# A change to a kernel

A Trainium2 kernel in Tile for eight cores. Each change is traced through the code before it is run; then its result is given, and at the end why.

## The inputs

From the reference program:

~~~python
kernel_name = 'mk_xattn_ffn_d2_seqx_r8_5f8f22'
~~~

The reference program's inputs, by name, type and shape, before any split over the cores:

~~~text
x: bfloat16 [8, 256, 128]
ctx_1024: bfloat16 [8, 256, 128]
L0_xattn_wq_w: bfloat16 [128, 1024]
L0_xattn_wq_b: bfloat16 [1024]
L0_xattn_wk_w: bfloat16 [128, 1024]
L0_xattn_wk_b: bfloat16 [1024]
L0_xattn_wv_w: bfloat16 [128, 1024]
L0_xattn_wv_b: bfloat16 [1024]
L0_xattn_mk: bfloat16 [1, 128, 1024]
L0_xattn_mv: bfloat16 [1, 128, 1024]
L0_xattn_wo_w: bfloat16 [1024, 128]
L0_xattn_wo_b: bfloat16 [128]
L0_ffn_router_w: bfloat16 [128, 8]
L0_ffn_router_b: bfloat16 [8]
L0_ffn_w1: bfloat16 [8, 128, 1024]
L0_ffn_w2: bfloat16 [8, 512, 128]
L1_xattn_Wq: bfloat16 [128, 128]
L1_xattn_bq: bfloat16 [128]
L1_xattn_Wk: bfloat16 [128, 128]
L1_xattn_bk: bfloat16 [128]
L1_xattn_Wv: bfloat16 [128, 128]
L1_xattn_bv: bfloat16 [128]
L1_xattn_Wo: bfloat16 [128, 128]
L1_xattn_bo: bfloat16 [128]
L1_ffn_W1: bfloat16 [8, 128, 512]
L1_ffn_b1: bfloat16 [8, 512]
L1_ffn_W2: bfloat16 [8, 512, 128]
L1_ffn_b2: bfloat16 [8, 128]
L1_ffn_Wr: bfloat16 [128, 8]
L1_ffn_br: bfloat16 [8]
~~~

## The kernel

This version passes the check below.

~~~python
from concourse import mybir
from concourse.expressions_rust import RuntimeValue
from concourse.bass import RegisterHandles
from concourse.masks import make_identity
F32 = mybir.dt.float32
BF = mybir.dt.bfloat16
ACT = mybir.ActivationFunctionType
OP = mybir.AluOpType
AX = mybir.AxisListType
E = mybir.EngineType
def input_shard_spec():
    b = (("core_a", "core_b", "hbm"), None, None)
    return {"x": b, "ctx_1024": b}
def kernel(tc, ins, outs):
    nc = tc.nc
    with tc.sbuf_pool(name="w", bufs=1) as wp, tc.sbuf_pool(name="t", bufs=2) as tp:
        Body(tc, nc, ins, outs, wp, tp).run()
LAST = [(0, 0), (0, 1), (1, 0), (1, 1), (0, 2), (0, 3), (1, 2), (1, 3)]
class Body:
    P = 128
    SHIFT = 0.5
    def __init__(self, tc, nc, ins, outs, wp, tp):
        self.tc, self.nc, self.ins, self.out, self.wp, self.tp = tc, nc, ins, outs[0], wp, tp
        self.tiles = {}
    def W(self, shape, dt, name):
        if name not in self.tiles:
            self.tiles[name] = self.wp.tile(shape, dt, name=name)
        return self.tiles[name]
    def T(self, shape, dt, name, bufs=2):
        return self.tp.tile(shape, dt, name=name, tag=name, bufs=bufs)
    def bank(self, dt=F32, tag="m"):
        return self.pp.tile([128, 512 if dt == F32 else 1024], dt, name=tag, tag=tag, bufs=self.nb[tag])
    def big(self):
        return self.pp.tile([128, 2, 512], F32, name="sc", tag="sc", bufs=2)
    def warm(self, n, cols=256, tag="a"):
        b = self.bank(tag=tag)
        for _ in range(n):
            self.nc.tensor.matmul(b[:, 0:cols], lhsT=self.wz[:, 0:128], rhs=self.wz[:, 0:cols], start=True, stop=True)
    def loads(self):
        nc, ins, W, P = self.nc, self.ins, self.W, 128
        def bcast_row(v, n):
            return v[None, :].to_broadcast([P, n])
        self.x = x = W([P, 2, 128], BF, "x")
        self.ctx = ctx = W([P, 2, 128], BF, "ctx")
        self.wk = wk = W([P, 1024], BF, "wk")
        self.wq = wq = W([P, 1024], BF, "wq")
        self.wv = wv = W([P, 1024], BF, "wv")
        self.mk = mk = W([P, 1024], BF, "mk")
        self.mv = mv = W([P, 1024], BF, "mv")
        self.bvb = bvb = W([P, 1024], BF, "bvb")
        self.wo = wo = W([P, 8, 128], BF, "wo")
        self.stk = stk = W([16, 128], BF, "stk")
        nc.sync.dma_start(out=x[:], in_=ins["x"].rearrange("o (p t) d -> p (o t) d", p=P))
        nc.scalar.dma_start(out=ctx[:], in_=ins["ctx_1024"].rearrange("o (p t) d -> p (o t) d", p=P))
        nc.sync.dma_start(out=wk[:], in_=ins["L0_xattn_wk_w"][:, :])
        nc.sync.dma_start(out=stk[8:16, :], in_=ins["L0_xattn_wk_b"].rearrange("(c p) -> c p", p=P))
        nc.sync.dma_start(out=stk[0:8, :], in_=ins["L0_xattn_wq_b"].rearrange("(c p) -> c p", p=P))
        nc.scalar.preload_act_table_set("natural_log_exp_and_others")
        self.wz = W([P, 256], BF, "wz")
        nc.vector.memset(self.wz[:], 0.0)
        nc.sync.dma_start(out=wq[:], in_=ins["L0_xattn_wq_w"][:, :])
        nc.sync.dma_start(out=mk[:], in_=ins["L0_xattn_mk"].rearrange("o p d -> (o p) d"))
        nc.sync.dma_start(out=wv[:], in_=ins["L0_xattn_wv_w"][:, :])
        nc.sync.dma_start(out=bvb[:], in_=bcast_row(ins["L0_xattn_wv_b"], 1024))
        nc.sync.dma_start(out=mv[:], in_=ins["L0_xattn_mv"].rearrange("o p d -> (o p) d"))
        nc.sync.dma_start(out=wo[:], in_=ins["L0_xattn_wo_w"].rearrange("(c p) d -> p c d", p=P))
        self.l1w = l1w = W([P, 4, 128], BF, "l1w")
        for i, n in ((1, "Wk"), (2, "Wv")):
            nc.sync.dma_start(out=l1w[:, i, :], in_=ins["L1_xattn_" + n][:, :])
        self.idf = W([P, P], F32, "idf")
        make_identity(nc, self.idf[:])
        self.idb = W([P, P], BF, "idb")
        self.cen = W([P, P], BF, "cen")
        nc.gpsimd.tensor_scalar(self.cen[:], self.idf[:], -1.0 / 128.0, None, op0=OP.add)
        self.sel = W([P, 8], BF, "sel")
        nc.gpsimd.tensor_scalar(self.sel[:], self.idf[:, 0:8], 1.0 / (128.0 * self.SHIFT), None, op0=OP.mult)
        self.eps = W([P, 1], F32, "eps")
        nc.vector.memset(self.eps[:], 1e-5)
        self.ones = W([P, 256], BF, "ones")
        nc.vector.memset(self.ones[:], 0.0)
        nc.vector.memset(self.ones[0:1, :], 1.0)
        self.row = row = W([P, 3, 2, 128], BF, "row")
        nc.vector.memset(row[:], 0.0)
        self.bvr = W([P, 128], BF, "bvr")
        nc.vector.memset(self.bvr[:], 0.0)
        self.stk2 = W([P, 512], BF, "stk2")
        nc.vector.memset(self.stk2[:], 0.0)
        self.vau = W([P, 3, 16, 65], BF, "vau")
        nc.vector.memset(self.vau[:, :, :, 64:65], 1.0)
        self.onesf = W([P, 1], F32, "onesf")
        nc.vector.memset(self.onesf[:], 1.0)
        self.neg = W([P, 1], F32, "neg")
        nc.vector.memset(self.neg[:], -1.0)
        self.qk = W([P, 2, 16, 9], F32, "qk")
        nc.vector.memset(self.qk[:, :, :, 8:9], 1e-6)
        rt = W([P, 2, 8], BF, "rt")
        nc.vector.memset(rt[:], 0.0)
        for i, n in enumerate(["L0_xattn_wo_b", "L1_xattn_bk", "L1_xattn_bo"]):
            nc.gpsimd.dma_start(out=row[0:1, i], in_=ins[n][None, None, :].to_broadcast([1, 2, 128]))
        nc.gpsimd.dma_start(out=self.bvr[0:1, :], in_=ins["L1_xattn_bv"][None, :])
        nc.gpsimd.dma_start(out=rt[:, 0, :], in_=ins["L0_ffn_router_w"][:, :])
        self.bd = bd = W([P, 16, 8], F32, "bd")
        nc.gpsimd.memset(bd[:], 1.0)
        nc.gpsimd.affine_select(out=bd[:], in_=bd[:], pattern=[[-8, 16], [0, 8]], compare_op=OP.is_ge,
                                fill=0.0, base=0, channel_multiplier=1)
        nc.gpsimd.affine_select(out=bd[:], in_=bd[:], pattern=[[8, 16], [0, 8]], compare_op=OP.is_ge,
                                fill=0.0, base=7, channel_multiplier=-1)
        self.rc = W([P, 2, 9], F32, "rc")
        nc.gpsimd.memset(self.rc[:, :, 8:9], -4.0)
        self.rank = W([P, 2, 8], F32, "rank")
        for e in range(8):
            nc.gpsimd.memset(self.rank[:, :, e:e + 1], float(8 - e))
        nc.gpsimd.dma_start(out=rt[:, 1, :], in_=ins["L1_ffn_Wr"][:, :])
        self.rbb = rbb = W([P, 2, 8], BF, "rbb")
        nc.gpsimd.dma_start(out=rbb[:, 0, :], in_=bcast_row(ins["L0_ffn_router_b"], 8))
        nc.gpsimd.dma_start(out=rbb[:, 1, :], in_=bcast_row(ins["L1_ffn_br"], 8))
        self.bqr = W([P, 128], BF, "bqr")
        nc.gpsimd.dma_start(out=self.bqr[:], in_=bcast_row(ins["L1_xattn_bq"], 128))
        self.bq1 = W([P, 128], F32, "bq1")
        nc.gpsimd.tensor_scalar(self.bq1[:], self.bqr[:], 1.0, None, op0=OP.add)
        nc.gpsimd.dma_start(out=self.stk2[0:8, :], in_=ins["L1_ffn_b1"][:, :])
        for i, n in ((0, "Wq"), (3, "Wo")):
            nc.gpsimd.dma_start(out=l1w[:, i, :], in_=ins["L1_xattn_" + n][:, :])
        self.b2 = W([8, 128], BF, "b2")
        nc.gpsimd.dma_start(out=self.b2[:], in_=ins["L1_ffn_b2"][:, :])
        self.rtf = W([P, 2, 8], F32, "rtf")
        nc.gpsimd.tensor_copy(self.rtf[:], rt[:])
        self.w1a = W([P, 8, 1024], BF, "w1a")
        self.w2a = W([P, 8, 4, 128], BF, "w2a")
        self.w1b = W([P, 8, 512], BF, "w1b")
        self.w2b = W([P, 8, 4, 128], BF, "w2b")
        for e in range(0, 8, 2):
            nc.sync.dma_start(out=self.w1a[:, e:e + 2, :], in_=ins["L0_ffn_w1"][e:e + 2].rearrange("e p f -> p e f"))
            nc.sync.dma_start(out=self.w2a[:, e:e + 2],
                              in_=ins["L0_ffn_w2"][e:e + 2].rearrange("e (p c) d -> p e c d", p=P))
        for e in range(0, 8, 4):
            nc.sync.dma_start(out=self.w1b[:, e:e + 4, :], in_=ins["L1_ffn_W1"][e:e + 4].rearrange("e p f -> p e f"))
            nc.sync.dma_start(out=self.w2b[:, e:e + 4],
                              in_=ins["L1_ffn_W2"][e:e + 4].rearrange("e (p c) d -> p e c d", p=P))
    def ln_stats(self, src):
        nc = self.nc
        st = [self.T([128, 6], F32, "bnst%d" % t) for t in range(2)]
        ag = self.T([128, 2, 2], F32, "bnag")
        rs = self.T([128, 2], F32, "rs")
        for t in range(2):
            nc.vector.bn_stats(st[t][:], src(t))
        for t in range(2):
            nc.vector.bn_aggr(ag[:, t, :], st[t][:])
        lnv = self.T([128, 2], F32, "lnv")
        nc.scalar.activation(lnv[:], ag[:, :, 1], ACT.Ln, bias=self.eps[:])
        nc.scalar.activation(rs[:], lnv[:], ACT.Exp, scale=-0.5)
        return [(ag[:, t, :], rs[:, t:t + 1]) for t in range(2)]
    def ln_apply(self, src, dst, stats):
        ag, rs = stats
        self.nc.vector.tensor_scalar(dst, src, ag[:, 0:1], rs, op0=OP.subtract, op1=OP.mult)
    def ln_split(self, src):
        st = self.ln_stats(src)
        xc = self.T([128, 128], F32, "xc")
        self.nc.vector.tensor_scalar(xc[:], src(1), st[1][0][:, 0:1], None, op0=OP.subtract)
        def scaled(d0, d1):
            self.nc.scalar.activation(d1, xc[:], ACT.Copy, scale=st[1][1])
            self.ln_apply(src(0), d0, st[0])
        return st, scaled
    def transposed(self, src, ident, dt):
        ps = self.bank(dt)
        for t in range(2):
            self.nc.tensor.transpose(ps[:, t * 128:(t + 1) * 128], src[:, t, :], ident[:])
        return ps[:, 0:256]
    def router(self, hT, layer, dt):
        nc, P = self.nc, 128
        l = self.T([P, 2, 8], F32, "lg")
        mx = self.T([P, 2], F32, "mx")
        d = self.T([P, 2, 8], F32, "dl")
        th = self.T([P, 2, 8], F32, "thl")
        wm = self.T([P, 2, 8], F32, "wm")
        mr = self.T([P, 2], F32, "mr")
        oh = self.T([P, 2, 8], F32, "oh")
        sm = self.T([P, 2], F32, "sm")
        gm = self.W([P, 2, 8], dt, "gm%d" % layer)
        box = []
        def logits():
            box.append(self.bank())
            for t in range(2):
                nc.tensor.matmul(box[0][:, t * 8:(t + 1) * 8], lhsT=hT[:, t * 128:(t + 1) * 128],
                                 rhs=self.rtf[:, layer, :], start=True, stop=True)
        def diffs():
            nc.vector.tensor_tensor(l[:], box[0][:, 0:16].rearrange("p (t e) -> p t e", t=2),
                                    self.rbb[:, layer, :].unsqueeze(1).to_broadcast([P, 2, 8]), op=OP.add)
            nc.vector.tensor_reduce(mx[:], l[:], axis=AX.X, op=OP.max)
            nc.vector.tensor_tensor(d[:], l[:], mx[:].unsqueeze(2).to_broadcast([P, 2, 8]), op=OP.subtract)
            nc.gpsimd.tensor_scalar(wm[:], d[:], 0.0, None, op0=OP.is_equal)
            nc.gpsimd.tensor_tensor(wm[:], wm[:], self.rank[:], op=OP.mult)
        def onehot():
            nc.vector.tensor_reduce(mr[:], wm[:], axis=AX.X, op=OP.max)
            nc.vector.tensor_scalar(th[:], th[:], 1.0, None, op0=OP.add)
            yield
            nc.vector.tensor_tensor(oh[:], wm[:], mr[:].unsqueeze(2).to_broadcast([P, 2, 8]), op=OP.is_equal)
            nc.vector.reciprocal(self.rc[:, :, 0:8], th[:])
            yield
            nc.vector.tensor_reduce(sm[:], self.rc[:], axis=AX.X, op=OP.add)
            yield
            nc.vector.reciprocal(sm[:], sm[:])
            yield
            nc.vector.scalar_tensor_tensor(gm[:], oh[:], 0.5, sm[:].unsqueeze(2).to_broadcast([P, 2, 8]),
                                           op0=OP.mult, op1=OP.mult)
            yield
        def exps():
            nc.scalar.activation(th[:], d[:], ACT.Tanh, scale=-0.5)
        steps = onehot()
        def gates(n):
            for _ in range(n):
                next(steps)
        return gm, logits, diffs, exps, gates
    def prologue(self):
        nc, P, W = self.nc, 128, self.W
        self.ctxT = W([P, 256], BF, "ctxT")
        self.hxT = W([P, 256], BF, "hxT")
        self.bqk = W([P, 16], F32, "bqk")
        self.kT = W([P, 8, 384], BF, "kT")
        self.qT = W([P, 8, 256], BF, "qT")
        hx = W([P, 1, 128], BF, "hx")
        hx1 = W([P, 128], BF, "hx1")
        wt = self.big()
        def warm(n):
            for _ in range(n):
                nc.tensor.matmul(wt[:, 0, 0:256], lhsT=self.wz[:, 0:128], rhs=self.wz[:], start=True, stop=True)
        kq = self.big()
        warm(11)
        nc.vector.tensor_copy(self.idb[:], self.idf[:])
        st, scaled = self.ln_split(lambda t: self.x[:, t, :])
        ps = self.transposed(self.ctx, self.idb, BF)
        warm(2)
        nc.vector.tensor_copy(self.ctxT[:], ps)
        scaled(hx[:, 0, :], hx1[:])
        for j in range(2):
            nc.tensor.matmul(kq[:, 0, j * 256:(j + 1) * 256], lhsT=self.wk[:, j * 128:(j + 1) * 128], rhs=self.ctxT[:],
                             start=True, stop=True)
        stps = self.bank(BF)
        nc.tensor.transpose(stps[:, 0:16], self.stk[0:16, :], self.idb[0:16, 0:16])
        nc.scalar.copy(self.bqk[:], stps[:, 0:16])
        ps = self.bank(BF)
        nc.tensor.transpose(ps[:, 128:256], hx1[:], self.idb[:])
        nc.tensor.transpose(ps[:, 0:128], hx[:, 0, :], self.idb[:])
        nc.vector.tensor_copy(self.hxT[:], ps[:, 0:256])
        for j in range(2):
            nc.scalar.activation(self.kT[:, j, 0:256], kq[:, 0, j * 256:(j + 1) * 256], ACT.Identity,
                                 bias=self.bqk[:, 8 + j:9 + j])
        warm(1)
        for j in range(2):
            pq = self.bank()[:, 0:256]
            nc.tensor.matmul(pq, lhsT=self.wq[:, j * 128:(j + 1) * 128], rhs=self.hxT[:], start=True, stop=True)
            if j == 0:
                nc.scalar.activation(self.qT[:, j, :], pq, ACT.Identity, bias=self.bqk[:, j:j + 1])
            else:
                nc.vector.tensor_scalar(self.qT[:, j, :], pq, self.bqk[:, j:j + 1], None, op0=OP.add)
    def kproj(self, c2):
        self.kproj_out(c2, self.kproj_mm(c2))
    def kproj_mm(self, c2):
        nc = self.nc
        pk = self.bank()
        for j in range(2):
            c = 2 * c2 + j
            nc.tensor.matmul(pk[:, j * 256:(j + 1) * 256], lhsT=self.wk[:, c * 128:(c + 1) * 128], rhs=self.ctxT[:],
                             start=True, stop=True)
        return pk
    def kproj_out(self, c2, pk):
        nc, P, kT = self.nc, 128, self.kT
        nc.vector.tensor_tensor(kT[:, 2 * c2:2 * c2 + 2, 0:256], pk[:].rearrange("p (j t) -> p j t", j=2),
                                self.bqk[:, 8 + 2 * c2:10 + 2 * c2].unsqueeze(2).to_broadcast([P, 2, 256]), op=OP.add)
    def mkT(self, lo, hi):
        nc, kT, n = self.nc, self.kT, hi - lo
        pm = self.bank(BF)
        for i in range(n):
            nc.tensor.transpose(pm[:, i * 128:(i + 1) * 128], self.mk[:, (lo + i) * 128:(lo + i + 1) * 128], self.idb[:])
        nc.vector.tensor_copy(kT[:, lo:hi, 256:384], pm[:, 0:n * 128].rearrange("p (a b) -> p a b", a=n))
    def qproj(self, c2, dve=False):
        nc = self.nc
        pq = self.bank()
        for j in range(2):
            c = 2 * c2 + j
            nc.tensor.matmul(pq[:, j * 256:(j + 1) * 256], lhsT=self.wq[:, c * 128:(c + 1) * 128], rhs=self.hxT[:],
                             start=True, stop=True)
        if dve:
            nc.vector.tensor_tensor(self.qT[:, 2 * c2:2 * c2 + 2, :], pq[:].rearrange("p (j t) -> p j t", j=2),
                                    self.bqk[:, 2 * c2:2 * c2 + 2].unsqueeze(2).to_broadcast([128, 2, 256]), op=OP.add)
            return
        for j in range(2):
            c = 2 * c2 + j
            nc.scalar.activation(self.qT[:, c, :], pq[:, j * 256:(j + 1) * 256], ACT.Identity,
                                 bias=self.bqk[:, c:c + 1])
    def vproj(self, n, t):
        nc, vau = self.nc, self.vau
        pv = self.bank()
        nc.tensor.matmul(pv[:], lhsT=self.ctxT[:, t * 128:(t + 1) * 128], rhs=self.wv[:, n * 512:(n + 1) * 512],
                         start=True, stop=True)
        nc.vector.tensor_tensor(vau[:, t, 8 * n:8 * n + 8, 0:64], pv[:].rearrange("p (h d) -> p h d", h=8),
                                self.bvb[:, n * 512:(n + 1) * 512].rearrange("p (h d) -> p h d", h=8), op=OP.add)
        if t == 1:
            nc.vector.tensor_copy(vau[:, 2, 8 * n:8 * n + 8, 0:64],
                                  self.mv[:, n * 512:(n + 1) * 512].rearrange("p (h d) -> p h d", h=8))
    def smm(self, dst, c, h, k):
        lo = 64 * h
        self.nc.tensor.matmul(dst, lhsT=self.kT[lo:lo + 64, c, k * 128:(k + 1) * 128],
                              rhs=self.qT[lo:lo + 64, c, :], start=True, stop=True)
    def exp_of(self, s):
        e = self.T([128, 2, 512], BF, "e", bufs=9)
        self.nc.scalar.activation(e[:], s[:], ACT.Exp, scale=0.125)
        return e
    def score_ctx(self, c):
        s = self.big()
        for k in range(2):
            for h in range(2):
                self.smm(s[:, h, k * 256:(k + 1) * 256], c, h, k)
        return self.exp_of(s)
    def score_mem(self, g):
        s = self.big()
        for i in range(2):
            for h in range(2):
                self.smm(s[:, h, i * 256:(i + 1) * 256], 2 * g + i, h, 2)
        return self.exp_of(s)
    def av(self, c, em, ec):
        for f in self.av_mm(c, em, ec):
            f()
    def av_mm(self, c, em, ec):
        nc, P = self.nc, 128
        i = c % 2
        o = self.bank()
        ov = o[:, 0:260].rearrange("p (s h d) -> p s h d", s=2, h=2)
        for s in range(2):
            for h in range(2):
                for k in (2, 0, 1):
                    src, col = (ec, k) if k < 2 else (em, i)
                    nc.tensor.matmul(ov[:, s, h, :], lhsT=src[:, h, col * 256 + s * 128:col * 256 + s * 128 + 128],
                                     rhs=self.vau[:, k, 2 * c + h, :], start=(k == 2), stop=(k == 1))
        def recip():
            nc.vector.reciprocal(self.rall[:, c], ov[:, :, :, 64])
        def scaled():
            nc.vector.tensor_tensor(self.on[:, :, c * 128:(c + 1) * 128].rearrange("p s (h d) -> p s h d", h=2),
                                    ov[:, :, :, 0:64], self.rall[:, c].unsqueeze(3).to_broadcast([P, 2, 2, 64]),
                                    op=OP.mult)
        return recip, scaled
    def o_tr(self, *cs, ps=None, copy=None):
        nc, n = self.nc, len(cs)
        ps = self.bank(BF) if ps is None else ps
        for i, c in enumerate(cs):
            for t in range(2):
                nc.tensor.transpose(ps[:, (2 * i + t) * 128:(2 * i + t + 1) * 128],
                                    self.on[:, t, c * 128:(c + 1) * 128], self.idb[:])
        (copy or nc.vector.tensor_copy)(self.oT[:, cs[0]:cs[0] + n, :],
                                        ps[:, 0:n * 256].rearrange("p (a b) -> p a b", a=n))
    def wo_mm(self, *cs):
        for c in cs:
            for t in range(2):
                self.nc.tensor.matmul(self.px[:, t * 128:(t + 1) * 128], lhsT=self.oT[:, c, t * 128:(t + 1) * 128],
                                      rhs=self.wo[:, c, :], start=False, stop=(c == 7), skip_group_check=True)
    def fold(self, e, tag):
        nc = self.nc
        p = self.bank(tag=tag)
        nc.tensor.matmul(p[:], lhsT=self.cen[:], rhs=self.w1b[:, e, :], start=True, stop=False)
        nc.tensor.matmul(p[:], lhsT=self.sel[:, e:e + 1].to_broadcast([128, 128]), rhs=self.stk2[:],
                         start=False, stop=True)
        return lambda copy: copy(self.w1c[:, e, :], p[:])
    def attention(self):
        nc, P, W = self.nc, 128, self.W
        self.on = W([P, 2, 1024], BF, "on")
        self.oT = W([P, 8, 256], BF, "oT")
        self.rall = W([P, 8, 2, 2], F32, "rall")
        self.px = self.pacc.tile([P, 512], F32, name="px", tag="px")
        ec, em = {}, {}
        def warm(n):
            for _ in range(n):
                nc.tensor.matmul(self.px[:, 256:512], lhsT=self.wz[:, 0:128], rhs=self.wz[:], start=True, stop=True)
        warm(4)
        ec[0] = self.score_ctx(0)
        ec[1] = self.score_ctx(1)
        self.mkT(0, 2)
        self.kproj(1)
        self.qproj(1, dve=True)
        em[0] = self.score_mem(0)
        self.vproj(0, 0)
        self.vproj(0, 1)
        self.mkT(2, 8)
        ec[2] = self.score_ctx(2)
        nc.tensor.matmul(self.px[:, 0:256], lhsT=self.ones[:, 0:128], rhs=self.row[:, 0].rearrange("p t d -> p (t d)"),
                         start=True, stop=False, skip_group_check=True)
        nc.tensor.matmul(self.px[:, 0:256], lhsT=self.idb[:], rhs=self.x[:].rearrange("p t d -> p (t d)"),
                         start=False, stop=False, skip_group_check=True)
        ec[3] = self.score_ctx(3)
        self.kproj(2)
        self.qproj(2)
        self.av(0, em[0], ec[0])
        em[1] = self.score_mem(1)
        self.av(1, em[0], ec[1])
        self.vproj(1, 0)
        ec[4] = self.score_ctx(4)
        self.o_tr(0, 1)
        ec[5] = self.score_ctx(5)
        self.kproj(3)
        self.qproj(3, dve=True)
        em[2] = self.score_mem(2)
        self.av(2, em[1], ec[2])
        self.wo_mm(0, 1)
        self.vproj(1, 1)
        ec[6] = self.score_ctx(6)
        r3, s3 = self.av_mm(3, em[1], ec[3])
        r3()
        em[3] = self.score_mem(3)
        s3()
        r4, s4 = self.av_mm(4, em[2], ec[4])
        r4()
        self.o_tr(2, 3)
        s4()
        ec[7] = self.score_ctx(7)
        r5, s5 = self.av_mm(5, em[2], ec[5])
        r5()
        s5()
        self.wo_mm(2, 3)
        r6, s6 = self.av_mm(6, em[3], ec[6])
        r6()
        s6()
        r7, s7 = self.av_mm(7, em[3], ec[7])
        self.o_tr(4, 5, copy=nc.scalar.copy)
        r7()
        s7()
        put = self.ctx_kv()
        b = self.pp.tile([P, 2, 1024], BF, name="sc", tag="sc", bufs=2)
        self.o_tr(6, ps=b[:, 0, :])
        put()
        self.o_tr(7)
        self.wo_mm(4, 5)
        self.wo_mm(6)
        self.wo_mm(7)
    def ctx_kv(self):
        nc, W = self.nc, self.W
        self.k1 = W([128, 2, 128], BF, "k1")
        self.kez = W([128, 2, 128], F32, "kez")
        self.kz = W([128, 2, 128], F32, "kz")
        self.v1T = W([128, 256], BF, "v1T")
        b = self.big()
        p, pv = b[:, 0, :], b[:, 1, :]
        nc.tensor.matmul(p[:, 0:256], lhsT=self.ones[:, 0:128], rhs=self.row[:, 1].rearrange("p t d -> p (t d)"),
                         start=True, stop=False, skip_group_check=True)
        for t in range(2):
            nc.tensor.matmul(p[:, t * 128:(t + 1) * 128], lhsT=self.ctxT[:, t * 128:(t + 1) * 128],
                             rhs=self.l1w[:, 1, :], start=False, stop=True, skip_group_check=True)
        nc.tensor.matmul(pv[:, 0:256], lhsT=self.bvr[:], rhs=self.ones[:], start=True, stop=False)
        nc.tensor.matmul(pv[:, 0:256], lhsT=self.l1w[:, 2, :], rhs=self.ctxT[:], start=False, stop=True)
        pk = p[:, 0:256].rearrange("p (t d) -> p t d", t=2)
        def put():
            nc.scalar.activation(self.kez[:], pk, ACT.Exp)
            nc.scalar.activation(self.kz[:], pk, ACT.Relu)
            nc.scalar.copy(self.v1T[:], pv[:, 0:256])
            nc.gpsimd.tensor_scalar(self.kez[:], self.kez[:], 1.0, None, op0=OP.min)
            nc.gpsimd.tensor_tensor(self.k1[:], self.kez[:], self.kz[:], op=OP.add)
        return put
    def ln_heads(self, src, table, shift=0.0, behind=None, nwarm=8):
        nc, P = self.nc, 128
        h = [self.T([P, 128], F32, "h%d" % t) for t in range(2)]
        hT = self.T([P, 256], BF, "hT")
        hTf = self.T([P, 256], F32, "hTf")
        st, scaled = self.ln_split(src)
        scaled(h[0][:], h[1][:])
        nc.scalar.preload_act_table_set(table)
        self.warm(nwarm)
        ps = self.bank()
        for t in (1, 0):
            nc.tensor.transpose(ps[:, t * 128:(t + 1) * 128], h[t][:], self.idf[:])
        self.warm(3)
        if shift:
            nc.vector.tensor_scalar(hT[:], ps[:, 0:256], shift, None, op0=OP.add)
        else:
            nc.vector.tensor_copy(hT[:], ps[:, 0:256])
        nc.vector.tensor_copy(hTf[:], ps[:, 0:256])
        if behind:
            behind()
        return hT, hTf
    def ffn0(self):
        nc, P, W = self.nc, 128, self.W
        pxv = self.px[:, 0:256].rearrange("p (t d) -> p t d", t=2)
        wqc, w1c = W([P, 128], BF, "wqc"), W([P, 8, 512], BF, "w1c")
        self.wqc, self.w1c = wqc, w1c
        self.x2 = x2 = W([P, 2, 128], F32, "x2")
        hT, hTf = self.ln_heads(lambda t: pxv[:, t, :], "silu_and_others",
                                behind=lambda: nc.vector.tensor_copy(x2[:], pxv))
        gm, logits, diffs, exps, gates = self.router(hTf, 0, F32)
        sl, gb, hs, ys = {}, {}, {}, {}
        def half(e, c2, h, tag):
            b = self.bank(tag=tag)
            w1v = self.w1a[:, e].rearrange("p (h f c) -> p h c f", h=2, c=4)
            for j in range(2):
                nc.tensor.matmul(b[:, j * 256:(j + 1) * 256], lhsT=w1v[:, h, 2 * c2 + j, :], rhs=hT[:],
                                 start=True, stop=True)
            return b
        def act(e, c2):
            b = half(e, c2, 0, "a")
            sl[e, c2] = self.T([P, 512], BF, "sl", bufs=4)
            nc.scalar.activation(sl[e, c2][:], b[:], ACT.Silu)
        def lin(e, c2):
            gb[e, c2] = half(e, c2, 1, "g")
        def cp(e, c2):
            g = self.T([P, 512], BF, "gcp", bufs=2)
            nc.scalar.copy(g[:], gb[e, c2][:])
            gb[e, c2] = g
        def prod(e, c2):
            if c2 == 0:
                hs[e] = self.T([P, 4, 256], BF, "hs", bufs=4)
            nc.vector.tensor_tensor(hs[e][:, 2 * c2:2 * c2 + 2, :].rearrange("p a b -> p (a b)"), gb[e, c2][:],
                                    sl[e, c2][:], op=OP.mult)
        def down(e):
            ys[e] = self.bank()
            for t, c in [(t, c) for t in range(2) for c in range(4)] if e < 7 else LAST:
                nc.tensor.matmul(ys[e][:, t * 128:(t + 1) * 128], lhsT=hs[e][:, c, t * 128:(t + 1) * 128],
                                 rhs=self.w2a[:, e, c, :], start=(c == 0 and (t == 0 or e < 7)), stop=(c == 3),
                                 skip_group_check=e == 7)
        def out(e, t, pool=False):
            y = ys[e][:, t * 128:(t + 1) * 128]
            if pool:
                sc = self.T([P, 128], F32, "ysc", bufs=3)
                nc.scalar.activation(sc[:], y, ACT.Copy, scale=gm[:, t, e:e + 1])
                nc.gpsimd.tensor_tensor(x2[:, t, :], sc[:], x2[:, t, :], op=OP.add)
            else:
                nc.vector.scalar_tensor_tensor(x2[:, t, :], y, gm[:, t, e:e + 1], x2[:, t, :],
                                               op0=OP.mult, op1=OP.add)
        act(0, 0)
        act(0, 1)
        logits()
        lin(0, 0)
        diffs()
        exps()
        lin(0, 1)
        prod(0, 0)
        gates(1)
        act(1, 0)
        prod(0, 1)
        gates(2)
        act(1, 1)
        lin(1, 0)
        lin(1, 1)
        for e in range(1, 8):
            last = e == 7
            if e in (1, 3, 5):
                cp(e, 1)
            if not last:
                act(e + 1, 0)
                act(e + 1, 1)
            down(e - 1)
            prod(e, 0)
            if e == 1:
                gates(1)
            if last:
                cp(e, 1)
            prod(e, 1)
            if e == 1:
                gates(1)
            if e == 4 and self.first:
                self.check_count()
                b = self.bank(tag="g")
                nc.tensor.matmul(b[:, 0:128], lhsT=self.cen[:], rhs=self.l1w[:, 0, :], start=True, stop=True)
                nc.scalar.copy(wqc[:], b[:, 0:128])
            if last:
                out(e - 1, 1, pool=True)
            out(e - 1, 0)
            if e == 5 and self.first:
                self.check_flag()
            if not last:
                out(e - 1, 1, pool=True)
            if not last:
                lin(e + 1, 0)
                lin(e + 1, 1)
        nc.scalar.preload_act_table_set("natural_log_exp_and_others")
        down(7)
        self.last_out = lambda t: out(7, t)
    def linear_attention(self):
        nc, P, W = self.nc, 128, self.W
        px, x2, first = self.px, self.x2, self.first
        xT = W([P, 256], BF, "xT")
        q1 = W([P, 2, 128], BF, "q1")
        z = W([P, 2, 128], F32, "z")
        ez = W([P, 2, 128], F32, "ez")
        def fold(e, tag, copy):
            if first:
                self.fold(e, tag)(copy)
        for t in range(2):
            self.last_out(t)
        if first:
            f0 = self.fold(0, "a")
        for t in range(2):
            p = self.bank()
            nc.tensor.transpose(p[:, 0:128], x2[:, t, :], self.idf[:])
            nc.scalar.copy(xT[:, t * 128:(t + 1) * 128], p[:, 0:128])
        st = self.ln_stats(lambda t: x2[:, t, :])
        if first:
            self.load_flag(E.DVE)
        self.warm(2, tag="g")
        pq = []
        for t in range(2):
            p = self.bank(tag="g")
            nc.tensor.matmul(p[:, 0:128], lhsT=xT[:, t * 128:(t + 1) * 128], rhs=self.wqc[:], start=True, stop=True)
            pq.append(p)
        for t in range(2):
            nc.vector.scalar_tensor_tensor(z[:, t, :], pq[t][:, 0:128], st[t][1], self.bq1[:],
                                           op0=OP.mult, op1=OP.add)
            nc.scalar.activation(ez[:, t, :], z[:, t, :], ACT.Exp, bias=self.neg[:])
        for t in range(2):
            nc.vector.scalar_tensor_tensor(q1[:, t, :], ez[:, t, :], 1.0, z[:, t, :], op0=OP.min, op1=OP.max)
        if first:
            f = [self.fold(e, tag) for e, tag in ((1, "a"), (2, "g"), (3, "g"))]
            for g in (f0, f[1], f[0], f[2]):
                g(nc.scalar.copy)
        nc.tensor.matmul(px[:, 0:256], lhsT=self.ones[:, 0:128], rhs=self.row[:, 2].rearrange("p t d -> p (t d)"),
                         start=True, stop=False, skip_group_check=True)
        pS = self.bank()
        for t in range(2):
            nc.tensor.matmul(pS[:, 0:128], lhsT=self.k1[:, t, :], rhs=q1[:, t, :], start=(t == 0), stop=(t == 1))
        fold(4, "a", nc.scalar.copy)
        nc.vector.tensor_tensor(self.qk[:, :, :, 0:8], q1[:].rearrange("p t (h d) -> p t h d", d=8),
                                self.k1[:].rearrange("p t (h d) -> p t h d", d=8), op=OP.mult)
        S = W([P, P], BF, "S")
        nc.vector.tensor_tensor(S[:], pS[:, 0:128], self.bd[:].rearrange("p a b -> p (a b)"), op=OP.mult)
        dn = W([P, 2, 16], F32, "dn")
        nc.vector.tensor_reduce(dn[:], self.qk[:], axis=AX.X, op=OP.add)
        nc.vector.reciprocal(dn[:], dn[:])
        pos = [self.bank(tag="g"), self.bank(tag="g")]
        for t in range(2):
            nc.tensor.matmul(pos[t][:, 0:128], lhsT=self.v1T[:, t * 128:(t + 1) * 128], rhs=S[:],
                             start=True, stop=True)
        if first:
            f5 = self.fold(5, "a")
        for t in range(2):
            nc.tensor.matmul(px[:, t * 128:(t + 1) * 128], lhsT=self.idf[:], rhs=x2[:, t, :],
                             start=False, stop=False, skip_group_check=True)
        o1 = W([P, 2, 128], BF, "o1")
        o1T = W([P, 256], BF, "o1T")
        pts = []
        for t in range(2):
            nc.vector.tensor_tensor(o1[:, t, :].rearrange("p (h d) -> p h d", d=8),
                                    pos[t][:, 0:128].rearrange("p (h d) -> p h d", d=8),
                                    dn[:, t, :].unsqueeze(2).to_broadcast([P, 16, 8]), op=OP.mult)
            ps = self.bank(BF)
            nc.tensor.transpose(ps[:, 0:128], o1[:, t, :], self.idb[:])
            pts.append(ps)
        nc.scalar.copy(o1T[:, 0:128], pts[0][:, 0:128])
        nc.vector.tensor_copy(o1T[:, 128:256], pts[1][:, 0:128])
        for t in range(2):
            nc.tensor.matmul(px[:, t * 128:(t + 1) * 128], lhsT=o1T[:, t * 128:(t + 1) * 128], rhs=self.l1w[:, 3, :],
                             start=False, stop=True, skip_group_check=True)
        self.later = []
        if first:
            f5(nc.scalar.copy)
            self.later = [self.fold(6, "g"), self.fold(7, "g")]
    def ffn1(self):
        nc, P, W = self.nc, 128, self.W
        px = self.px
        pxv = px[:, 0:256].rearrange("p (t d) -> p t d", t=2)
        later = self.later
        hT, hTf = self.ln_heads(lambda t: pxv[:, t, :], "gelu_and_others", shift=self.SHIFT, nwarm=6)
        if later:
            later[0](nc.vector.tensor_copy)
        gm, logits, diffs, exps, gates = self.router(hTf, 1, F32)
        acc = W([P, 2, 128], F32, "acc")
        hs, ys = {}, {}
        def up(e):
            w1v = self.w1c[:, e].rearrange("p (f c) -> p c f", c=4)
            hs[e] = self.T([P, 4, 256], BF, "hs", bufs=4)
            for c2 in range(2):
                b = self.bank(tag="ag"[c2])
                for j in range(2):
                    nc.tensor.matmul(b[:, j * 256:(j + 1) * 256], lhsT=w1v[:, 2 * c2 + j, :], rhs=hT[:],
                                     start=True, stop=True)
                nc.scalar.activation(hs[e][:, 2 * c2:2 * c2 + 2, :].rearrange("p a b -> p (a b)"), b[:], ACT.Gelu)
        def down(e):
            ys[e] = self.bank(tag="g" if e == 7 else "m")
            for t, c in [(t, c) for t in range(2) for c in range(4)] if e < 7 else LAST:
                nc.tensor.matmul(ys[e][:, t * 128:(t + 1) * 128], lhsT=hs[e][:, c, t * 128:(t + 1) * 128],
                                 rhs=self.w2b[:, e, c, :], start=(c == 0 and (t == 0 or e < 7)), stop=(c == 3),
                                 skip_group_check=e == 7)
        def out(e):
            for t in range(2):
                nc.vector.scalar_tensor_tensor(self.mine[:, t, :] if e == 7 else acc[:, t, :],
                                               ys[e][:, t * 128:(t + 1) * 128], gm[:, t, e:e + 1],
                                               acc[:, t, :], op0=OP.mult, op1=OP.add)
        nc.scalar.copy(acc[:], pxv)
        up(0)
        logits()
        if later:
            later[1](nc.vector.tensor_copy)
        diffs()
        up(1)
        exps()
        gates(5)
        self.first = False
        up(2)
        down(0)
        up(3)
        out(0)
        down(1)
        out(1)
        gT = self.T([8, 256], BF, "gT", bufs=1)
        for e in range(4, 8):
            up(e)
            down(e - 2)
            out(e - 2)
            if e == 4:
                pg = self.bank(tag="g")
                for t in range(2):
                    nc.tensor.transpose(pg[0:8, t * 128:(t + 1) * 128], gm[:, t, :], self.idf[:])
                nc.vector.tensor_copy(gT[:], pg[0:8, 0:256])
            if e == 5:
                pb = self.bank(tag="g")
                for t in range(2):
                    nc.tensor.matmul(pb[:, t * 128:(t + 1) * 128], lhsT=gT[:, t * 128:(t + 1) * 128], rhs=self.b2[:],
                                     start=True, stop=True)
                nc.vector.tensor_tensor(acc[:].rearrange("p t d -> p (t d)"), pb[:, 0:256],
                                        acc[:].rearrange("p t d -> p (t d)"), op=OP.add)
        for e in (6, 7):
            down(e)
            out(e)
    def gather(self):
        nc, tc, P = self.nc, self.tc, 128
        every = self.W([P, 8, 2, 128], BF, "every")
        with tc.collective(replica_groups=[list(range(8))], shared_outs=[every[:]], sems=1) as cc:
            (recv,) = cc.sems
            cc.remote_dma_broadcast_einops(every[:], self.mine[:], remote_sem=recv, repeat="R p t f -> S p R t f")
            cc.wait_inc(recv, 16, acquire=[every[:]])
        nc.sync.dma_start(out=self.out.rearrange("r (p t) d -> p r t d", p=P), in_=every[:])
    def run(self):
        tc = self.tc
        self.first = True
        self.mine = self.W([128, 2, 128], BF, "mine")
        with tc.psum_pool(name="pacc", bufs=1) as self.pacc, \
                tc.manual_schedule(engines={E.PE, E.Activation, E.DVE, E.SP}):
            self.loads()
            self.nb = {"m": 3}
            with tc.psum_pool(name="pA", bufs=2, reuse_waits="tile") as self.pp:
                self.prologue()
                self.attention()
            self.nb = {"m": 2, "a": 2, "g": 3}
            with tc.psum_pool(name="pB", bufs=2, reuse_waits="tile") as self.pp:
                self.ffn0()
                self.linear_attention()
                self.ffn1()
        for eng in (E.PE, E.Activation, E.SP, E.Pool):
            self.load_flag(eng)
        bad = RuntimeValue.of_register_unchecked(self.flag_regs, min_val=0, max_val=4096)
        with tc.If(bad > 0, preferred_fallthrough_block=False):
            self.recompute()
        self.gather()
    def check_count(self):
        nc, W = self.nc, self.W
        r = self.rall[:].rearrange("p c s h -> p (c s h)")
        lo = W([128, 32], F32, "lo")
        hi = W([128, 32], F32, "hi")
        nc.gpsimd.tensor_scalar(lo[:], r, 1e-25, None, op0=OP.is_ge)
        nc.gpsimd.tensor_scalar(hi[:], r, 1e25, None, op0=OP.is_le)
        nc.gpsimd.tensor_tensor(lo[:], lo[:], hi[:], op=OP.mult)
        self.cnt = W([128, 1], F32, "cnt")
        nc.vector.tensor_reduce(self.cnt[:], lo[:], axis=AX.X, op=OP.add)
    def check_flag(self):
        nc = self.nc
        p = self.bank()
        nc.tensor.matmul(p[0:1, 0:1], lhsT=self.cnt[:], rhs=self.onesf[:], start=True, stop=True)
        self.flag = self.W([1, 1], mybir.dt.int32, "flag")
        nc.vector.tensor_scalar(self.flag[:], p[0:1, 0:1], -1.0, 4096.0, op0=OP.mult, op1=OP.add)
        self.flag_regs = nc.alloc_registers("flag")
    def load_flag(self, eng):
        self.nc.regs_load([RegisterHandles([self.flag_regs[eng]])], self.flag[0:1, 0:1])
    def recompute(self):
        tc, kept = self.tc, self.tp
        with tc.sbuf_pool(name="ft", bufs=2) as self.tp, \
                tc.psum_pool(name="facc", bufs=1) as self.pacc:
            self.nb = {"m": 2, "a": 2, "g": 3}
            with tc.psum_pool(name="fB", bufs=2) as self.pp:
                self.exact_attention()
                self.ffn0()
                self.linear_attention()
                self.ffn1()
        self.tp = kept
    def exact_attention(self):
        nc, P, W = self.nc, 128, self.W
        nc.scalar.preload_act_table_set("natural_log_exp_and_others")
        self.on = W([P, 2, 1024], BF, "on")
        self.oT = W([P, 8, 256], BF, "oT")
        self.px = self.pacc.tile([P, 512], F32, name="px", tag="px")
        nc.tensor.matmul(self.px[:, 0:256], lhsT=self.ones[:, 0:128], rhs=self.row[:, 0].rearrange("p t d -> p (t d)"),
                         start=True, stop=False, skip_group_check=True)
        nc.tensor.matmul(self.px[:, 0:256], lhsT=self.idb[:], rhs=self.x[:].rearrange("p t d -> p (t d)"),
                         start=False, stop=False, skip_group_check=True)
        for c in range(8):
            for h in range(2):
                lo = 64 * h
                for t in range(2):
                    sc = self.bank(tag="g")
                    nc.tensor.matmul(sc[:, 0:384], lhsT=self.qT[lo:lo + 64, c, t * 128:(t + 1) * 128],
                                     rhs=self.kT[lo:lo + 64, c, :], start=True, stop=True)
                    nm = self.T([P, 1], F32, "nm")
                    nc.vector.tensor_reduce(nm[:], sc[:, 0:384], axis=AX.X, op=OP.max)
                    nc.vector.tensor_scalar(nm[:], nm[:], -0.125, None, op0=OP.mult)
                    e = self.T([P, 384], BF, "fe")
                    nc.scalar.activation(e[:], sc[:, 0:384], ACT.Exp, bias=nm[:], scale=0.125)
                    ps = self.bank(BF, tag="a")
                    for k in range(3):
                        nc.tensor.transpose(ps[:, k * 128:(k + 1) * 128], e[:, k * 128:(k + 1) * 128], self.idb[:])
                    eT = self.T([P, 384], BF, "feT")
                    nc.vector.tensor_copy(eT[:], ps[:, 0:384])
                    o = self.bank()
                    for k in range(3):
                        nc.tensor.matmul(o[:, 0:65], lhsT=eT[:, k * 128:(k + 1) * 128], rhs=self.vau[:, k, 2 * c + h, :],
                                         start=(k == 0), stop=(k == 2))
                    r = self.T([P, 1], F32, "fr")
                    nc.vector.reciprocal(r[:], o[:, 64:65])
                    nc.vector.tensor_scalar(self.on[:, t, c * 128 + lo:c * 128 + lo + 64], o[:, 0:64], r[:], None,
                                            op0=OP.mult)
            self.o_tr(c)
            self.wo_mm(c)
~~~

## The check

Each version is built for the chip and then run in the instruction-level simulator with its race detector on. The run must end, and the outputs must be finite and agree with the reference within bounds. A version can fail by a data race, a semaphore race, a deadlock, NaN or inf, wrong values, a read of memory that it has not written, or a refusal by the build. The simulator fills memory that was never written with NaN and refuses most reads of bytes that still belong to an earlier tile. Tile gives a tile its slot at its first write; tiles of one tag take their slots in the order in which the code first writes them, while other ready work may be reordered; a deadlock over slots is found when the kernel is built.

## Change 1, to the kernel above

~~~diff
--- before.py
+++ after.py
@@ -2,6 +2,7 @@
 from concourse.expressions_rust import RuntimeValue
 from concourse.bass import RegisterHandles
 from concourse.masks import make_identity
+from concourse.libnrt import PhysicalAddress, get_dma_mask_from_physical, logical_to_physical_core_id
 F32 = mybir.dt.float32
 BF = mybir.dt.bfloat16
 ACT = mybir.ActivationFunctionType
@@ -720,8 +721,16 @@
         every = self.W([P, 8, 2, 128], BF, "every")
         with tc.collective(replica_groups=[list(range(8))], shared_outs=[every[:]], sems=1) as cc:
             (recv,) = cc.sems
-            cc.remote_dma_broadcast_einops(every[:], self.mine[:], remote_sem=recv, repeat="R p t f -> S p R t f")
-            cc.wait_inc(recv, 16, acquire=[every[:]])
+            for arm in tc.SwitchCoreId([E.Pool], n=128):
+                rank = arm.logical % 8
+                first = arm.logical - rank
+                to = logical_to_physical_core_id(first)
+                pa = PhysicalAddress.from_phys(to)
+                masks = [get_dma_mask_from_physical(logical_to_physical_core_id(first + r), to) for r in range(8)]
+                cc.remote_dma(every[:, rank], self.mine[:], remote_sem=recv, pid=pa.pnc, routing_id=pa.rid,
+                              dma_engine_mask=masks[rank])
+                if rank == 0:
+                    cc.wait_inc(recv, sum(bin(m).count("1") for m in masks), acquire=[every[:]])
         nc.sync.dma_start(out=self.out.rearrange("r (p t) d -> p r t d", p=P), in_=every[:])
     def run(self):
         tc = self.tc
~~~

### Trace

1. The diff, hunk by hunk.
 - Imports: three names come from `concourse.libnrt`. No buffer is touched.
 - `gather`: the `remote_dma_broadcast_einops` call and the `wait_inc(recv, 16, ...)` that every core ran are removed.
 - Added: a `SwitchCoreId([E.Pool], n=128)` loop. Each arm issues one `remote_dma` from `self.mine[:]` into `every[:, rank]` on one target core, counted on `recv`. The wait and its acquire move under `if rank == 0`.
 - Unchanged: `every` is [128, 8, 2, 128] BF, the collective has one semaphore, and the final `nc.sync.dma_start(out=..., in_=every[:])` remains outside the loop.

2. Shapes. `self.mine` is W([128, 2, 128], BF). `every[:, rank]` with rank in 0..7 is [128, 2, 128] BF. That is 2*128*2 = 512 bytes per partition on both sides, with no cast. The eight slices fill 8*512 = 4096 bytes, the whole row of `every`. No slice overlaps another and no index exceeds 7, so bounds and write overlap are sound.

3. The switch arms by hand.
 - Logical 0: rank 0, `first` = 0, `to` = physical of 0. It sends `mine` into core 0's `every[:, 0]`.
 - Logical 3: rank 3, `first` = 0, the same `to`. It sends into core 0's `every[:, 3]`.
 - Logical 7: rank 7, into core 0's `every[:, 7]`.
 - Logical 127: rank 7, `first` = 120, into core 120's `every[:, 7]`.
 With a group of eight, core 0 therefore receives all eight slices. Cores 1 to 7 are never a destination: `to` depends on `first` alone. Under the removed call, `repeat="R p t f -> S p R t f"` delivered to all S = 8 cores.

4. Does the wait on core 0 match its increments? The old count was 16. The new count is `sum(bin(m).count("1") for m in masks)`, with one mask per sender r, computed for the same target. Sender r passes `masks[rank]`, which is the entry for its own rank, since `masks[r]` is built from `first + r`. If each engine in a mask posts one increment, the total equals the sum. The Trainium skill's DMA page says that each participating engine's last descriptor is a strongly ordered +1 that lands after that engine's data, so only the full count means all the data landed. A full sum is what is waited on. How `remote_dma` itself treats a mask is not printed, so that part is unseen, but the printed arithmetic is consistent.

5. Could different increments meet that wait? `recv` is the only semaphore of the collective and this is the only wait on it. It asks for the total of all senders, so no partial set satisfies it. On cores 1 to 7 nothing increments `recv` and nothing waits. No core waits for something that never arrives, as only rank 0's arm holds the wait and rank 0 is the target. The receiver's readiness is handled by `tc.collective(... shared_outs=[every[:]])`, whose body is not printed. No hang follows from the shown lines.

6. Is the source ready? `self.mine` is written by `out(7)` in `ffn1`, through `self.mine[:, t, :] if e == 7`, for t = 0 and 1. All 512 bytes per partition are covered. If the recompute branch runs, it writes them again before `gather`. The new reader names the same tile, so Tile sees the dependency from DVE to the Pool issue. Nothing rewrites `mine` afterwards.

7. Does the output store on core 0 wait for the arrivals? The acquire names `every[:]` in the arm on Pool, and the store that follows on SP reads the same tile. The tracked dependency orders SP after the Pool arm, and on core 0 that arm contains the full wait. Core 0 then stores eight finite rows.

8. Who writes `every` on cores 1 to 7 before the store? The candidate writers are listed below.
 - `self.W([P, 8, 2, 128], BF, "every")` only names the tile. No memset follows, and a search of `loads`, `ffn0`, `linear_attention` and `ffn1` finds no other use of the name.
 - Core 3's `remote_dma` carries `pid=pa.pnc`, which is core 0, so `every[:, 3]` written there is core 0's memory and not core 3's.
 - No other core targets core 3.
 Its 4096 bytes per partition thus have no writer on that core.

9. Is the store skipped on those cores? `nc.sync.dma_start(out=self.out.rearrange(...), in_=every[:])` stands at function level, after both the loop and the `with`. It has no condition on rank, so cores 1 to 7 execute it. Tile may count `every` as written, so the build has no evident reason to refuse. At run time the bytes are still untouched fill.

10. Could the bytes hold something earlier? `every` comes from pool `w` with bufs=1 and a name of its own, and that pool stays open for the whole kernel. Its slot is not shared with another tag, so the bytes were never written rather than left over from a tile. The simulator fills them with NaN. The DMA of seven cores reads that fill and would put NaN in all eight rows of their outputs.

11. Would only core 0's output count? The printed code has an `input_shard_spec` and nothing that restricts the output to one core. The earlier version took care to give every core the full result. Whether the comparison looks at one core only is not shown. Even then, the check forbids a read of unwritten memory, and that read happens on seven cores.

12. Weighing. Seven cores read `every` with no writer, on every schedule, at the last store. NaN in their output is the consequence of that read and comes after it. Semaphore counts and shapes hold as far as printed. The remaining hope for a pass is that cores other than the first are neither examined nor checked for unwritten reads. The forecast is a read of never-written memory.

Verdict before the run: it reads memory that it has not written, or goes out of bounds (chance of passing: 17 in 100).

### Result

The version read memory that it had not written, or went out of bounds.

~~~text
concourse.bass_interp.WorkerFailure: Worker process crashed during simulation: 2 (exit code 1), 4 (exit code 1)
Worker 2 raised RuntimeError: Attempt to read data for sbuf tensor every_2597 (id: 393) accessed memory that's uninitialized
(The other workers' errors are in this exception's `raised`, and on stderr.)
~~~

## Trying a fix

Step 8 found it: worker 2 reads every_2597, the tile `every`, which no core writes there because `to` comes from `first` alone. Worker 4 also crashed, but its message is not printed. Every core stores the gathered result, so each needs all eight sends and its own wait.

~~~diff
--- before.py
+++ after.py
@@ -725,11 +725,11 @@
                 rank = arm.logical % 8
                 first = arm.logical - rank
-                to = logical_to_physical_core_id(first)
-                pa = PhysicalAddress.from_phys(to)
-                masks = [get_dma_mask_from_physical(logical_to_physical_core_id(first + r), to) for r in range(8)]
-                cc.remote_dma(every[:, rank], self.mine[:], remote_sem=recv, pid=pa.pnc, routing_id=pa.rid,
-                              dma_engine_mask=masks[rank])
-                if rank == 0:
-                    cc.wait_inc(recv, sum(bin(m).count("1") for m in masks), acquire=[every[:]])
+                cores = [logical_to_physical_core_id(first + r) for r in range(8)]
+                for to in cores:
+                    pa = PhysicalAddress.from_phys(to)
+                    cc.remote_dma(every[:, rank], self.mine[:], remote_sem=recv, pid=pa.pnc, routing_id=pa.rid,
+                                  dma_engine_mask=get_dma_mask_from_physical(cores[rank], to))
+                masks = [get_dma_mask_from_physical(c, cores[rank]) for c in cores]
+                cc.wait_inc(recv, sum(bin(m).count("1") for m in masks), acquire=[every[:]])
         nc.sync.dma_start(out=self.out.rearrange("r (p t) d -> p r t d", p=P), in_=every[:])
     def run(self):
~~~

Each core now receives eight disjoint slices, and its announced count sums exactly the masks its eight senders use, so the SP store waits for all 4096 bytes per partition. The explicit masked sends stay. New risks are eight sends per arm naming one local slice and 1024 sends in the program text; the unseen rules of `remote_dma` for masks and for a send to the own core remain. A pass is somewhat likelier than not. Chance of passing: 66 in 100.

The patched version passed the check.

The pass confirms that a writer for every core's `every` removes the refusal, and that the mask sums match the arrivals at each receiver; the patched version was not run on a chip. It cures the fault: all ranks get eight slices and announce their own count. It gives up the change's single destination. A store made conditional on rank 0 is another place; no run shows whether the comparison would accept it.

## Why change 1 failed

The deciding rule, no read of memory that was never written, comes from the stated check. Before the change, the broadcast's push to all S = 8 cores gave each core's buffer its writers, and each core's own acquire held the store until they had landed.

No wait alone can help: `wait_inc` declares that the semaphore will gain a count, and the join pads the other arms' count without bringing data. On a chip (not run) the failing version would store stale bytes on ranks 1 to 7, while rank 0 is unaffected by this fault.

The trace in hindsight. The forecast was right, by the real cause: steps 3, 8 and 9 decided it.

Step 5, "nothing increments `recv` and nothing waits" on cores 1 to 7, is false: the join pads those arms up to rank 0's total, and the store after it waits for that.

Step 7, "orders SP after the Pool arm, and on core 0 that arm contains the full wait", is false: this kernel's `wait_inc` holds no engine, and the store itself waits through `acquire=[every[:]]`.

The result settles the doubt in step 12: other cores are checked for unwritten reads. The NaN that steps 10 and 12 place in the outputs did not come about, because the simulator refused the read itself. Step 11 stays open, since the patched version fills every core's buffer. Step 4's mask counting rested on unprinted behaviour; the patched version's pass, with a sum of the same form on every core, supports it.

To carry over. When a broadcast to all cores becomes a send to one core, list for every other core who writes the receive buffer before each later read that this core runs; a padded semaphore count brings no data.
